# A change to a kernel

A Trainium2 kernel in raw Bass. Each change is traced through the code before it is run; then its result is given, and at the end why.

## The inputs

From the reference program:

~~~python
kernel_name = 'mk_adaln_ffn_d2_seqx_r8_699d55'
~~~

The reference program's inputs, by name, type and shape:

~~~text
x: float32 [128, 32, 512]
itok_B_8_3872: int32 [128]
itok_B_6_15: int32 [128]
L0_cond_log_dt: float32 [32]
L0_cond_C: float32 [32, 64, 2]
L0_cond_log_A_real: float32 [32, 64]
L0_cond_A_imag: float32 [32, 64]
L0_cond_D: float32 [32]
L0_ffn_W_base: float32 [512, 512]
L0_ffn_b_base: float32 [512]
L0_ffn_W_gate: float32 [8, 512]
L0_ffn_W_thr: float32 [512]
L0_ffn_b_thr: float32 [1]
L0_ffn_A_w: float32 [8, 16, 512]
L0_ffn_B_w: float32 [8, 512, 16]
L1_cond_base_weight: float32 [512, 512]
L1_cond_base_bias: float32 [512]
L1_cond_lora_A_w: float32 [32, 16, 512]
L1_cond_lora_B_w: float32 [32, 512, 16]
L1_ffn_gate_w: float32 [1792, 512]
L1_ffn_gate_su: float32 [1792, 4]
L1_ffn_gate_sv: float32 [4, 512]
L1_ffn_up_w: float32 [1792, 512]
L1_ffn_up_su: float32 [1792, 4]
L1_ffn_up_sv: float32 [4, 512]
L1_ffn_down_w: float32 [512, 1792]
L1_ffn_down_su: float32 [512, 4]
L1_ffn_down_sv: float32 [4, 1792]
~~~

## The kernel

This version passes the check below. Parts that the changes do not touch are left out, as marked.

~~~python
from contextlib import ExitStack
import math
import concourse.bass as bass
from concourse import mybir
F32 = mybir.dt.float32
F32R = mybir.dt.float32r
I32 = mybir.dt.int32
U32 = mybir.dt.uint32
ALU = mybir.AluOpType
ACT = mybir.ActivationFunctionType
AX = mybir.AxisListType
P = 128
BATCH, SEQ, DIM = 128, 32, 512
KD = DIM // P
NSTATE = 64
KROW = 640
EXPERTS, RANK0 = 8, 16
AGW = EXPERTS * RANK0 + EXPERTS + 2
ADAPTERS, RANK1 = 32, 16
HID = 1792
CH = HID // P
LR = 4
GW = HID // KD
SC_MOV = (0, HID, 2 * HID)
SC_STAT = (2 * HID + DIM, 2 * HID + 2 * DIM, 2 * HID + 3 * DIM)
SC_ALL = 3 * HID + 3 * DIM
GT = 512
NG = BATCH * SEQ // GT
UT = 256
LA, LC = 16, 32
PH_S, PH_C, PH_Q, NPH = 0, LA + 2, 2 * LA + 2, 2 * LA + 2 + LC
NDEC = LA + LC
HQ = 16
LOG2E = 1.4426950408889634
MAGIC = 12582912.0
LN2_HI, LN2_LO = 0.693359375, -2.12194440e-4
TWO_PI_1 = round(2 * math.pi * 2**9) / 2**9
TWO_PI_2 = 2 * math.pi - TWO_PI_1
HALF_TURN = 0.5 - 2.0**-24
PASSES = ((0, 0), (0, 1), (1, 0))
H_BANK = ((3, 0), (1, 2))
Z_BANK = (((3, 1), (0, 2)), ((2, 2), (3, 2)))
def wait(eng, sem, value):
    if isinstance(value, int) and value <= 0:
        return
    eng.wait_ge(sem, value)
def build(nc, t):
    ctx = ExitStack()
    with ctx:
        def sem(name):
            return ctx.enter_context(nc.semaphore(name))
        def sb(name, shape, dt=F32, scope=ctx):
            return scope.enter_context(nc.sbuf_tensor(name, shape, dt))
        def ps(name, shape, scope):
            return scope.enter_context(nc.psum_tensor(name, shape, F32))
        gate_w = sb("gate_w", [P, KD, HID])
        up_w = sb("up_w", [P, KD, HID])
        down_w = sb("down_w", [P, CH, DIM])
        wstage = sb("wstage", [P, KD, DIM])
        ident = sb("ident", [P, P])
        bias1 = sb("bias1", [P, KD])
        blockmask = sb("blockmask", [P, UT])
        idx_i = sb("idx_i", [P, 2 * NG], I32)
        idx_f = sb("idx_f", [P, 2 * NG])
        idx_u = sb("idx_u", [P, 2 * NG], U32)
        rowid = sb("rowid", [P, 1])
        a_raw = sb("a_raw", [P, DIM])
        b_raw = sb("b_raw", [P, DIM])
        sa = ExitStack()
        base_r = sb("base_r", [P, 2, KD, DIM], F32R, sa)
        ag_raw = sb("ag_raw", [P, KD, AGW], F32, sa)
        ag_r = sb("ag_r", [P, KD, 2, AGW], F32R, sa)
        ag_sum = sb("ag_sum", [P, AGW], F32, sa)
        moeb_raw = sb("moeb_raw", [P, DIM], F32, sa)
        moeb_r = sb("moeb_r", [P, 2, DIM], F32R, sa)
        mask = sb("mask", [P, DIM], F32, sa)
        bias0 = sb("bias0", [P, DIM], F32, sa)
        len_i = sb("len_i", [P, 1], I32, sa)
        len_f = sb("len_f", [P, 1], F32, sa)
        nbthr = sb("nbthr", [P, 2], F32, sa)
        xa = sb("xa", [P, 2, DIM], F32, sa)
        um = sb("um", [P, 2, KD, P], F32, sa)
        ut_r = sb("ut_r", [P, 2, 2, KD, P], F32R, sa)
        small = sb("small", [P, 2, 64], F32, sa)
        hw = sb("hw", [P, P], F32, sa)
        hwt_r = sb("hwt_r", [P, 2, 2, P], F32R, sa)
        scales_r = sb("scales_r", [P, SC_ALL], F32R, sa)
        mask_t = sb("mask_t", [P, KD, P], F32, sa)
        len_row = sb("len_row", [P, P], I32, sa)
        len_rowf = sb("len_rowf", [P, P], F32, sa)
        place = sb("place", [P, KD], F32, sa)
        s4 = ExitStack()
        pack = sb("pack", [P, 6, SEQ], F32, s4)
        mult = sb("mult", [P, NPH], F32, s4)
        offs = sb("offs", [P, 5], F32, s4)
        e_in = sb("e_in", [P, 2, SEQ], F32, s4)
        e_t = sb("e_t", [P, 2, SEQ], F32, s4)
        e_k = sb("e_k", [P, 2, SEQ], F32, s4)
        e_r = sb("e_r", [P, 2, SEQ], F32, s4)
        e_h = sb("e_h", [P, 2, SEQ], F32, s4)
        e_p = sb("e_p", [P, 2, SEQ], I32, s4)
        e_out = sb("e_out", [P, 2, SEQ], F32, s4)
        dpad = sb("dpad", [1, SEQ * LC], F32, s4)
        em1 = sb("em1", [P, SEQ], F32, s4)
        rho = sb("rho", [P, SEQ], F32, s4)
        theta = sb("theta", [P, SEQ], F32, s4)
        theta_h = sb("theta_h", [P, SEQ], F32R, s4)
        turns = sb("turns", [P, SEQ], F32, s4)
        theta_l = sb("theta_l", [P, SEQ], F32, s4)
        cw = sb("cw", [P, 18, SEQ], F32, s4)
        pfac = sb("pfac", [P, SEQ, LA], F32, s4)
        decay = sb("decay", [P, SEQ, NDEC], F32, s4)
        zeros = sb("zeros", [SEQ, 2, P], F32, s4)
        trig = sb("trig", [P, SEQ, NPH], F32, s4)
        GR, GI, INV2 = (cw[:, n, :] for n in (15, 16, 17))
        gate_flat = gate_w[:].rearrange("p k i -> p (k i)")
        ph_t, ph_h, ph_l = (gate_flat[:, n * SEQ * NPH:(n + 1) * SEQ * NPH].rearrange("p (h n) -> p h n", n=NPH)
                            for n in range(3))
        k_r = gate_flat[0:LA, 0:2 * SEQ * LC].rearrange("a (s h c) -> a s h c", s=2, c=LC).bitcast(F32R)
        scales_raw = down_w[:].rearrange("p c n -> p (c n)")[:, 0:SC_ALL]
        s4.close()
        toep = sb("toep", [P, 2, 2, DIM], F32R, sa)
        xr = sb("xr", [P, 2, DIM], F32, sa)
        ym = sb("ym", [P, DIM], F32, sa)
        yt_r = sb("yt_r", [P, 2, 2, KD, P], F32R, sa)
        x1t = sb("x1t", [P, 2, DIM], F32, sa)
        pa = ExitStack()
        ps_y = ps("ps_y", [P, DIM], pa)
        ps_ty = ps("ps_ty", [P, KD, P], pa)
        ps_s = ps("ps_s", [P, DIM], pa)
        ps_th = ps("ps_th", [P, DIM], pa)
        ps_w = [ps(f"ps_w{n}", [P, DIM], pa) for n in range(2)]
        ps_b = [ps(f"ps_b{n}", [P, DIM], pa) for n in range(2)]
        ps_k = [ps_y, ps_b[0]]
        free_banks = (ps_y, ps_ty[:].rearrange("p k n -> p (k n)"))
        pa.close()
        sa.close()
        sB = ExitStack()
        proj_r = sb("proj_r", [P, 2, KD, DIM], F32R, sB)
        at_r = sb("at_r", [P, 2, KD, P], F32R, sB)
        bg_r = sb("bg_r", [P, 2, DIM], F32R, sB)
        hm = sb("hm", [P, UT], F32, sB)
        hm_r = sb("hm_r", [P, 2, 2, UT], F32R, sB)
        xt = sb("xt", [P, 2, DIM], F32, sB)
        xt_r = [sb(f"xt_r{n}", [P, 2, KD, UT], F32R, sB) for n in range(2)]
        z_r = sb("z_r", [P, 2, KD, GT], F32R, sB)
        gate_r = [sb(f"gate_r{n}", [P, 2, KD, P], F32R, sB) for n in range(2)]
        up_r = [sb(f"up_r{n}", [P, 2, KD, P], F32R, sB) for n in range(2)]
        down_r = [sb(f"down_r{n}", [P, 2, DIM], F32R, sB) for n in range(2)]
        silu = sb("silu", [P, GT], F32, sB)
        act32 = sb("act32", [P, GT], F32, sB)
        act_r = [sb(f"act_r{n}", [P, 2, GT], F32R, sB) for n in range(2)]
        res = sb("res", [P, GT // P, DIM], F32, sB)
        pB = ExitStack()
        acc = [ps(f"acc{n}", [P, DIM], pB) for n in range(GT // P)]
        bank = [ps(f"bank{n}", [P, GT], pB) for n in range(4)]
        pB.close()
        sB.close()
        s_par = sem("s4_params_in")
        s_cst = sem("constants_in")
        s_w0 = sem("block0_weights_in")
        s_w0b = sem("block0_small_weights_in")
        s_proj = sem("proj_weights_in")
        s_big = [sem(f"{n}_weights_in") for n in ("up", "down", "gate")]
        s_scl = sem("scales_in")
        s_zero = sem("scales_zeroed")
        s_thi = sem("scales_high")
        s_tsp = sem("scales_split")
        s_wfull = sem("scale_tile_full")
        s_wmul = sem("scale_tile_applied")
        s_step = sem("s4_vector_step")
        s_th = sem("theta_parts")
        s_prod = sem("phase_products")
        s_inv = sem("reciprocal_of_A")
        s_pstep = sem("s4_gpsimd_step")
        s_red = sem("phases_reduced")
        s_sin = sem("sines")
        s_decp = sem("decay_exponents")
        s_dec = sem("decays")
        s_fac = sem("factors")
        s_k = sem("kernels_in_psum")
        s_kh = sem("kernels_high")
        s_ks = sem("kernels_split")
        s_kz = sem("kernel_pad_zeroed")
        s_kout = sem("kernels_in_dram")
        s_whi = sem("block0_weights_high")
        s_wsp = sem("block0_weights_split")
        s_mask = sem("mask_made")
        s_g = sem("s4_coefficients")
        x_in = [sem(f"x_in{n}") for n in range(2)]
        toep_in = [sem(f"toeplitz_in{n}") for n in range(2)]
        xr_in = [sem(f"x_residual_in{n}") for n in range(2)]
        x1_out = [sem(f"x1_out{n}") for n in range(2)]
        um_done = sem("x_masked")
        ut_hi = sem("u_high")
        ut_done = sem("u_split")
        conv_done = sem("conv_done")
        ym_done = sem("y_masked")
        ty_done = sem("y_transposed")
        yt_hi = sem("y_high")
        yt_done = sem("y_split")
        ag_done = sem("lora_and_gates_done")
        ag_copied = sem("lora_and_gates_copied")
        sh_done = sem("gate_logits_shifted")
        ex_done = sem("gate_exps_done")
        g_step = sem("gate_vector_step")
        w_done = sem("expert_weights")
        hw_done = sem("h_weighted")
        thw_done = sem("h_transposed")
        hwt_hi = sem("h_high")
        hwt_done = sem("h_split")
        base_done = sem("base_done")
        moe_done = sem("mixture_done")
        xb_done = sem("residual_and_bias")
        x1_done = sem("x1_made")
        xt_in = sem("x1_tile_in")
        res_in = sem("residual_in")
        out_made = sem("out_made")
        out_out = sem("out_stored")
        idx_ready = sem("row_indices")
        idx_step = sem("row_index_step")
        s_b1 = sem("block1_constants_in")
        a_in = sem("adapter_a_in")
        b_in = sem("adapter_b_in")
        proj_hi = sem("proj_high")
        proj_split = sem("proj_split")
        xt_hi = sem("x1_high")
        xt_split = sem("x1_split")
        at_hi = sem("adapter_a_high")
        at_split = sem("adapter_a_split")
        bg_hi = sem("adapter_b_high")
        bg_split = sem("adapter_b_split")
        hm_made = sem("lora_h_masked")
        hm_hi = sem("lora_h_high")
        hm_split = sem("lora_h_split")
        z_hi = sem("z_high")
        z_split = sem("z_split")
        gate_hi = sem("gate_chunk_high")
        gate_split = sem("gate_chunk_split")
        up_hi = sem("up_chunk_high")
        up_split = sem("up_chunk_split")
        down_hi = sem("down_chunk_high")
        down_split = sem("down_chunk_split")
        silu_done = sem("silu_done")
        mul_done = sem("hidden_made")
        act_hi = sem("hidden_high")
        act_split = sem("hidden_split")
        down_done = sem("down_done")
        tile_done = sem("last_tiles_done")
        tile_made = sem("last_tiles_made")
        full = [sem(f"bank{n}_full") for n in range(4)]
        x_d, out_d = t["x"], t["out"]
        x_t = t["x_t"]
        x1_d = nc.dram_tensor("x1_scratch", (BATCH, SEQ, DIM), F32, kind="Internal").ap()
        k_d = nc.dram_tensor("kernel_scratch", (SEQ, 2, KROW), F32, kind="Internal").ap()
        x1_tok = x1_d.rearrange("b h d -> (b h) d")
        out_tok = out_d.rearrange("b h d -> (b h) d")
        def tile_ops(m, a, q):
            if m == 2:
                return (scales_r[:, SC_STAT[2] + a * P:SC_STAT[2] + (a + 1) * P],
                        scales_r[:, SC_MOV[2]:SC_MOV[2] + DIM], down_w[:, a, :], DIM)
            w = gate_w if m == 0 else up_w
            return (scales_r[:, SC_STAT[m] + a * P:SC_STAT[m] + (a + 1) * P],
                    scales_r[:, bass.ds(q * GW + SC_MOV[m], GW)], w[:, a, bass.ds(q * GW, GW)], GW)
        def position(i, off):
            if isinstance(i, int):
                h = 2 * i + off
                return h, h % 2, h // 2
            return 2 * i + off, off % 2, i + off // 2
        def exists(h):
            return not isinstance(h, int) or 0 <= h < SEQ
        DOWN_TURNS = 4
        def down_tile(c):
            return 2 * KD * KD + c, 2, c, 0
        def phase_a(eng, turn):
            for h in range(-5, 2):
                turn(0, h, [])
            for m, first, end in ((1, 1, 5), (0, 5, 9), (None, 9, SEQ // 2 - 3)):
                with eng.Fori(first, end) as i:
                    for off in range(2):
                        turn(i, off, [] if m is None else
                             [(4 * (i - 1) + 2 * off + j, m, 2 * off + j, i - first) for j in range(2)])
            for n, h in enumerate(range(SEQ - 6, SEQ + 1)):
                turn(0, h, [down_tile(2 * n + j) for j in range(2)] if n < DOWN_TURNS else [])
        def at_chunk(c):
            return (c, c % 2, c // 2) if isinstance(c, int) else c
        def pair(i, first):
            return 2 * i + first, first % 2, i + first // 2
        block = ctx.enter_context(nc.Block())
        @block.sync
        def _(sp):
# ... lines 292 to 295 left out
            sp.dma_start(place[:], t["place"]).then_inc(s_cst, 16)
            sp.dma_start(ident[:], t["ident"]).then_inc(s_cst, 16)
            sp.dma_start(dpad[:], t["d_row"]).then_inc(s_cst, 16)
            sp.dma_start(mask[:], t["iota"].partition_broadcast(P)).then_inc(s_cst, 16)
            sp.dma_start(len_i[:], t["lengths"]).then_inc(s_cst, 16)
            sp.dma_start(nbthr[:, 0:1], t["b_thr"].partition_broadcast(P)).then_inc(s_cst, 16)
            sp.dma_start(bias0[:], t["b_base"].partition_broadcast(P)).then_inc(s_cst, 16)
            def load_x(i, off):
                h, slot, k = position(i, off)
                if exists(h):
                    wait(sp, um_done, h - 1)
                    sp.dma_start(xa[:, slot, :], x_t[bass.ds(h, 1)].rearrange("a p n -> p (a n)")
                                 ).then_inc(x_in[slot], 16)
            sp.dma_start(wstage[:], t["base_wt"].rearrange("(k p) n -> p k n", p=P)).then_inc(s_w0, 16)
            sp.dma_start(ag_raw[:], t["ag_wt"].rearrange("(k p) n -> p k n", p=P)).then_inc(s_w0b, 16)
            sp.dma_start(moeb_raw[:], t["moe_bt"]).then_inc(s_w0b, 16)
            load_x(0, 0)
            load_x(0, 1)
            sp.wait_ge(s_zero, 2)
            for q in range(4):
                sp.dma_start(scales_raw[32 * q:32 * q + LR, :], t["scales"]).then_inc(s_scl, 16)
            sp.dma_start(bias1[:], t["bias1_cols"]).then_inc(s_b1, 16)
            sp.dma_start(blockmask[:], t["blockmask"]).then_inc(s_b1, 16)
            sp.dma_start(idx_i[:], t["adapter_rows"]).then_inc(s_b1, 16)
            sp.dma_start(rowid[:], t["rank_rows"]).then_inc(s_b1, 16)
            sp.wait_ge(s_kz, 1)
            sp.dma_start(k_d[:, :, 0:P - 1], zeros[:, :, 0:P - 1]).then_inc(s_kout, 16)
            def store_kernels(j):
                sp.wait_ge(s_ks, j + 1)
                for part in range(2):
                    dst = bass.AP(tensor=k_d.tensor, offset=j * (SEQ // 2) * 2 * KROW + part * KROW + P - 1,
                                  ap=[[LC, LA], [2 * KROW, SEQ // 2], [1, LC]])
                    sp.dma_start(dst, k_r[:, part, j * SEQ // 2:(j + 1) * SEQ // 2, :].bitcast(F32)
                                 ).then_inc(s_kout, 16)
            store_kernels(0)
            sp.wait_ge(s_kout, 48)
            def load_toep(i, off):
                h, slot, k = position(i, off)
                if exists(h):
                    wait(sp, conv_done, h - 1)
                    src = bass.AP(tensor=k_d.tensor, offset=h * (2 * KROW), ap=[[1, P], [KROW, 2], [1, DIM]])
                    sp.dma_start(toep[:, slot, :, :].bitcast(F32), src).then_inc(toep_in[slot], 16)
            def load_xr(i, off):
                h, slot, k = position(i, off)
                if exists(h):
                    wait(sp, x1_done, h - 1)
                    sp.dma_start(xr[:, slot, :], x_d[:, bass.ds(h, 1), :].rearrange("b a d -> b (a d)")
                                 ).then_inc(xr_in[slot], 16)
            def store_x1(i, off):
                h, slot, k = position(i, off)
                if exists(h):
                    sp.wait_ge(x1_done, h + 1)
                    sp.dma_start(x1_d[:, bass.ds(h, 1), :].rearrange("b a d -> b (a d)"), x1t[:, slot, :]
                                 ).then_inc(x1_out[slot], 16)
            def turn(i, off, _):
                load_toep(i, off + 3)
                if isinstance(i, int) and off == -3:
                    store_kernels(1)
                    sp.wait_ge(s_kout, 80)
                if isinstance(i, int) and off == 0:
                    sp.wait_ge(s_wsp, 2)
                    sp.dma_start(wstage[:], t["proj_wt"].rearrange("(k p) n -> p k n", p=P)).then_inc(s_proj, 16)
                if not (isinstance(i, int) and 2 * i + off + 5 < 2):
                    load_x(i, off + 5)
                load_xr(i, off + 1)
                store_x1(i, off - 1)
            phase_a(sp, turn)
            for slot in range(2):
                sp.wait_ge(x1_out[slot], 16 * (SEQ // 2))
            def load_xt(g, u):
                s = 2 * g + u
                if u:
                    sp.wait_ge(full[1], 10 * g + 1)
                elif not isinstance(g, int) or g:
                    sp.wait_ge(full[1], 10 * g - 8)
                sp.dma_start(xt[:], x1_tok[bass.ds(s * UT, UT), :].rearrange("(t p) d -> p t d", p=P)
                             ).then_inc(xt_in, 16)
            def load_res(g):
                wait(sp, out_out, 16 * g)
                sp.dma_start(res[:], x1_tok[bass.ds(g * GT, GT), :].rearrange("(t p) d -> p t d", p=P)
                             ).then_inc(res_in, 16)
            def store_out(g):
                sp.wait_ge(out_made, g + 2)
                sp.dma_start(out_tok[bass.ds(g * GT, GT), :].rearrange("(t p) d -> p t d", p=P), res[:]
                             ).then_inc(out_out, 16)
            load_xt(0, 0)
            load_xt(0, 1)
            load_xt(1, 0)
            load_res(0)
            load_xt(1, 1)
            store_out(0)
            with sp.Fori(1, NG - 1) as g:
                load_xt(g + 1, 0)
                load_res(g)
                load_xt(g + 1, 1)
                store_out(g)
            load_res(NG - 1)
            for n in range(GT // P):
                sp.wait_ge(tile_made, n + 1)
                sp.dma_start(out_tok[(NG - 1) * GT + n * P:(NG - 1) * GT + (n + 1) * P, :], res[:, n, :]
                             ).then_inc(out_out, 16)
            sp.wait_ge(out_out, 16 * (NG - 1 + GT // P))
        @block.gpsimd
        def _(pool):
            pool.memset(scales_raw[:, 0:SC_STAT[0]], 0.0).then_inc(s_zero, 1)
            pool.wait_ge(s_par, 48)
            pool.wait_ge(s_th, 1)
            def times(v, n0, n1, h0=0, h1=SEQ):
                return (v[:, h0:h1].unsqueeze(2).to_broadcast([P, h1 - h0, n1 - n0]),
                        mult[:, n0:n1].unsqueeze(1).to_broadcast([P, h1 - h0, n1 - n0]), ALU.mult)
            for q in range(SEQ // HQ):
                h0, h1 = q * HQ, (q + 1) * HQ
                pool.tensor_tensor(ph_h[:, h0:h1], *times(theta_h[:].bitcast(F32), 0, NPH, h0, h1)).then_inc(s_prod, 1)
                pool.tensor_tensor(ph_l[:, h0:h1], *times(theta_l, 0, NPH, h0, h1)).then_inc(s_prod, 1)
            pool.tensor_tensor(decay[:, :, 0:LA], *times(rho, PH_S, PH_S + LA))
            pool.tensor_tensor(decay[:, :, LA:NDEC], *times(rho, PH_Q, NPH)).then_inc(s_decp, 1)
            psteps = [0]
            def pstep(ins):
                psteps[0] += 1
                ins.then_inc(s_pstep, 1)
                pool.wait_ge(s_pstep, psteps[0])
            pool.wait_ge(s_inv, 1)
            CR, CA, CB, CC, CD = (cw[:, n, :] for n in range(5))
            ci, ea, ai = pack[:, 4, :], e_out[:, 0, :], pack[:, 2, :]
            pool.tensor_tensor(CA, ci, ai, ALU.mult)
            pool.tensor_tensor(CD, ci, ea, ALU.mult)
            pstep(pool.tensor_tensor(CR, pack[:, 3, :], pack[:, 5, :], ALU.mult))
            pool.tensor_tensor(CB, CR, ea, ALU.mult)
            pstep(pool.tensor_tensor(CC, CR, ai, ALU.mult))
            pool.tensor_tensor(CA, CA, CB, ALU.subtract)
            pstep(pool.tensor_tensor(CC, CC, CD, ALU.add))
            pool.tensor_tensor(GR, CA, INV2, ALU.mult)
            pool.tensor_tensor(GI, CC, INV2, ALU.mult).then_inc(s_g, 1)
            pool.wait_ge(s_dec, 1)
            pool.wait_ge(s_sin, SEQ // HQ)
            pool.tensor_tensor(decay[:, :, LA:NDEC], decay[:, :, LA:NDEC], trig[:, :, PH_Q:NPH], ALU.mult
                               ).then_inc(s_fac, 1)
            pool.memset(zeros[:], 0.0).then_inc(s_kz, 1)
            pool.wait_ge(s_mask, 1)
            def mask_x(i, off):
                h, slot, k = position(i, off)
                if exists(h):
                    wait(pool, ut_done, h - 1)
                    pool.wait_ge(x_in[slot], 16 * (k + 1))
                    pool.tensor_tensor(um[:, slot], xa[:, slot].rearrange("p (j b) -> p j b", b=P), mask_t[:],
                                       ALU.mult).then_inc(um_done, 1)
            mask_x(0, 0)
            mask_x(0, 1)
            pool.wait_ge(s_cst, 16 * 8)
            pieces = []
            for m in (1, 0, 2):
                nm, ns = (DIM, HID) if m == 2 else (HID, DIM)
                pieces += [(SC_MOV[m], nm, 32, 64), (SC_MOV[m], nm, 96, 128), (SC_STAT[m], ns, 64, 128)]
            def low_scales(n, masked):
                n0, width, p0, p1 = pieces[n]
                pool.wait_ge(s_thi, 3)
                wait(pool, s_tsp, n)
                pool.wait_ge(um_done, masked)
                whole = scales_raw[p0:p1, n0:n0 + width]
                part = scales_r[p0:p1, n0:n0 + width]
                pool.tensor_tensor(part, whole, part.bitcast(F32), ALU.subtract).then_inc(s_tsp, 1)
                pool.wait_ge(s_tsp, n + 1)
            def add_bias(i, off):
                h, slot, k = position(i, off)
                if exists(h):
                    pool.wait_ge(xr_in[slot], 16 * (k + 1))
                    pool.tensor_tensor(xr[:, slot, :], xr[:, slot, :], bias0[:], ALU.add).then_inc(xb_done, 1)
            def turn(i, off, _):
                early = isinstance(i, int) and 2 * i + off < 2
                if not (early and 2 * i + off + 4 < 2):
                    mask_x(i, off + 4)
                if early:
                    h = 2 * i + off
                    for n in [h + 5] if h < 1 else (6, 7, 8):
                        low_scales(n, max(2, h + 5))
                add_bias(i, off)
            phase_a(pool, turn)
            pool.wait_ge(idx_ready, 1)
            for s in range(2 * NG):
                g, u = divmod(s, 2)
                row = bass.IndirectOffsetOnAxis(ap=idx_u[:, s:s + 1], axis=0)
                if s:
                    pool.wait_ge(full[2], 10 * g + 1 if u else 10 * g - 8)
                pool.indirect_dma_start(a_raw[:], None, t["lora_a"], row).then_inc(a_in, 16)
                wait(pool, bg_split, s)
                pool.indirect_dma_start(b_raw[:], None, t["lora_b"], row).then_inc(b_in, 16)
        @block.scalar
        def _(act):
            def high(out, in_):
                return act.activation(out, in_, ACT.Copy)
# ... lines 486 to 489 left out
            def high_scales(n):
                act.wait_ge(s_scl, 64)
                n0, n1 = (0, *SC_MOV[1:], SC_ALL)[n:n + 2]
                high(scales_r[:, n0:n1], scales_raw[:, n0:n1]).then_inc(s_thi, 1)
# ... lines 494 to 510 left out
            def u_high(i, off):
                h, slot, k = position(i, off)
                if exists(h):
                    act.wait_ge(um_done, h + 1)
                    wait(act, conv_done, h - 1)
                    high(ut_r[:, slot, 0], um[:, slot]).then_inc(ut_hi, 1)
# ... lines 517 to 523 left out
            def turn(i, off, tiles):
                h, slot, _ = position(i, off)
                p, pslot, _ = position(i, off - 1)
                if exists(p):
                    act.wait_ge(thw_done, p + 1)
                    wait(act, moe_done, p - 1)
                    high(hwt_r[:, pslot, 0], ps_th[:, 0:P]).then_inc(hwt_hi, 1)
                if not (isinstance(i, int) and 2 * i + off + 3 < 2):
                    u_high(i, off + 3)
                if exists(h):
                    act.wait_ge(ag_done, h + 1)
                    wait(act, hw_done, h)
                    act.activation(ag_sum[:], ps_s[:, AGW:2 * AGW], ACT.Copy).then_inc(ag_copied, 1)
                    sm = small[:, slot]
                    act.wait_ge(sh_done, h + 1)
                    act.activation(sm[:, 16:24], sm[:, 8:16], ACT.Exp, accum_out=sm[:, 1:2])
                    act.activation(sm[:, 2:3], ag_sum[:, EXPERTS * RANK0 + EXPERTS:EXPERTS * RANK0 + EXPERTS + 1],
                                   ACT.Exp, bias=nbthr[:, 1:2], scale=-1.0).then_inc(ex_done, 1)
                n, nslot, _ = position(i, off + 1)
                if exists(n):
                    act.wait_ge(ty_done, n + 1)
                    wait(act, base_done, n - 1)
                    high(yt_r[:, nslot, 0], ps_ty[:]).then_inc(yt_hi, 1)
                if isinstance(i, int) and -2 <= off <= 1:
                    k = off + 2
                    act.wait_ge(s_kout, 80)
                    act.dma_start(gate_w[:, k, :], t["gate_wt"][k * P:(k + 1) * P, :]).then_inc(s_big[0], 16)
                if tiles and tiles[0][1] == 1 and off == 0:
                    q = tiles[0][3]
                    act.wait_ge(s_tsp, 9)
                    act.dma_start(down_w[:, :, bass.ds(q * P, P)],
                                  t["down_wt"].rearrange("(c p) n -> p c n", p=P)[:, :, bass.ds(q * P, P)]
                                  ).then_inc(s_big[2], 16)
            phase_a(act, turn)
# ... lines 558 to 560 left out
            def split_gu(c):
                c, slot, _ = at_chunk(c)
                high(gate_r[slot][:, 0], gate_w[:, :, bass.ds(c * P, P)]).then_inc(gate_hi, 1)
                high(up_r[slot][:, 0], up_w[:, :, bass.ds(c * P, P)]).then_inc(up_hi, 1)
            def unit_in(g, u):
                for j in range(2):
                    act.wait_ge(full[j], 10 * g + u + 1)
                    high(xt_r[u][:, 0, 2 * j:2 * j + 2, :], bank[j][:].rearrange("p (k n) -> p k n", k=2)
                         ).then_inc(xt_hi, 1)
                act.wait_ge(full[2], 10 * g + u + 1)
                high(at_r[:, 0], bank[2][:].rearrange("p (k n) -> p k n", k=KD)).then_inc(at_hi, 1)
            def unit_b(g, u):
                if u:
                    b, n = Z_BANK[0][1]
                    act.wait_ge(full[b], 10 * g + n + 1)
                act.wait_ge(b_in, 16 * (2 * g + u + 1))
                high(bg_r[:, 0], b_raw[:]).then_inc(bg_hi, 1)
            def unit_h(g, u):
                act.wait_ge(hm_made, 2 * g + u + 1)
                high(hm_r[:, u, 0], hm[:]).then_inc(hm_hi, 1)
            def unit_z(g, u, j):
                b, n = Z_BANK[u][j]
                act.wait_ge(full[b], 10 * g + n + 1)
                for o in range(2):
                    k = 2 * j + o
                    last = act.activation(z_r[:, 0, k, u * UT:(u + 1) * UT], bank[b][:, o * UT:(o + 1) * UT],
                                          ACT.Identity, bias=bias1[:, k:k + 1])
                last.then_inc(z_hi, 1)
            def chunk(g, c, nxt, mid=None):
                cc, slot, k = at_chunk(c)
                n = CH * g + cc
                act.wait_ge(down_done, n + 1)
                high(down_r[slot][:, 0], down_w[:, bass.ds(cc, 1), :].rearrange("p a d -> p (a d)")
                     ).then_inc(down_hi, 1)
                act.wait_ge(full[2 * slot], 10 * g + 4 + k)
# ... lines 596 to 600 left out
                high(act_r[slot][:, 0], act32[:]).then_inc(act_hi, 1)
                if nxt is not None:
                    split_gu(nxt)
            def group(g, last):
                with act.Fori(0, CH // 2 - 1) as i:
                    chunk(g, pair(i, 0), pair(i, 2))
                    chunk(g, pair(i, 1), pair(i, 3))
                if last:
                    chunk(g, CH - 2, None)
                    chunk(g, CH - 1, None)
                    return
                chunk(g, CH - 2, 0)
                chunk(g, CH - 1, 1, mid=lambda: unit_in(g + 1, 0))
                unit_rest(g + 1)
            def unit_rest(g, mid=None):
                unit_b(g, 0)
                unit_h(g, 0)
                unit_in(g, 1)
                if mid:
                    mid()
                unit_z(g, 0, 0)
                unit_h(g, 1)
                unit_b(g, 1)
                unit_z(g, 0, 1)
                unit_z(g, 1, 0)
                unit_z(g, 1, 1)
# ... lines 627 to 633 left out
        def _(dve):
            def low(out, whole, high_):
                return dve.tensor_tensor(out, whole, high_.bitcast(F32), ALU.subtract)
# ... lines 637 to 641 left out
            def step(ins):
                steps[0] += 1
                ins.then_inc(s_step, 1)
                dve.wait_ge(s_step, steps[0])
            def expm1(n, x):
                T, K, R, H, PW = (v[:, 0:n] for v in (e_t, e_k, e_r, e_h, e_p))
                step(dve.tensor_scalar(e_in[:, 0:n], x, -87.0, 88.0, ALU.max, ALU.min))
                x = e_in[:, 0:n]
                step(dve.tensor_scalar(T, x, LOG2E, MAGIC + 127.0, ALU.mult, ALU.add))
                step(dve.tensor_scalar(K, T, -(MAGIC + 127.0), None, ALU.add))
                step(dve.tensor_single_scalar(PW, T.bitcast(I32), 23, op=ALU.logical_shift_left))
                step(dve.scalar_tensor_tensor(R, K, -LN2_HI, x, ALU.mult, ALU.add))
                step(dve.scalar_tensor_tensor(R, K, -LN2_LO, R, ALU.mult, ALU.add))
                step(dve.tensor_scalar(H, R, 1.0 / 5040, None, ALU.mult))
                for c in (1.0 / 720, 1.0 / 120, 1.0 / 24, 1.0 / 6, 0.5, 1.0):
                    step(dve.scalar_tensor_tensor(H, H, c, R, ALU.add, ALU.mult))
# ... lines 658 to 672 left out
            for q in range(SEQ // HQ):
                hs = slice(q * HQ, (q + 1) * HQ)
                T, H, L = ph_t[:, hs], ph_h[:, hs], ph_l[:, hs]
# ... lines 676 to 733 left out
            def u_low(i, off):
                h, slot, k = position(i, off)
                if exists(h):
                    dve.wait_ge(ut_hi, h + 1)
                    low(ut_r[:, slot, 1], um[:, slot], ut_r[:, slot, 0]).then_inc(ut_done, 1)
# ... lines 739 to 754 left out
            def apply_scales(tile, banks=ps_w):
                n, m, a, q = tile
                _, _, w, width = tile_ops(m, a, q)
                dve.wait_ge(s_big[m], 16 if m == 1 else 64)
                dve.wait_ge(s_wfull, n + 1)
                dve.tensor_tensor(w, w, banks[a % 2][:, 0:width], ALU.mult).then_inc(s_wmul, 1)
            GS = 9
            def turn(i, off, tiles):
# ... lines 763 to 767 left out
                if exists(h):
# ... lines 769 to 771 left out
                    def gstep(ins):
                        done[0] += 1
                        ins.then_inc(g_step, 1)
                        dve.wait_ge(g_step, GS * h + done[0])
                    dve.wait_ge(ag_copied, h + 1)
                    gstep(dve.tensor_tensor(ag_sum[:], ag_sum[:], ps_s[:, 0:AGW], ALU.add))
                    gstep(dve.tensor_reduce(sm[:, 0:1], ag_sum[:, e0:e0 + EXPERTS], AX.X, ALU.max))
                    dve.tensor_scalar(sm[:, 8:16], ag_sum[:, e0:e0 + EXPERTS], sm[:, 0:1], None, ALU.subtract
                                      ).then_inc(sh_done, 1)
                if not (isinstance(i, int) and 2 * i + off + 3 < 2):
                    u_low(i, off + 3)
                if exists(h):
# ... lines 784 to 797 left out
                    dve.tensor_tensor(hw[:].rearrange("p (e r) -> p e r", r=RANK0),
                                      ag_sum[:, 0:e0].rearrange("p (e r) -> p e r", r=RANK0),
                                      sm[:, 32:40].unsqueeze(2).to_broadcast([P, EXPERTS, RANK0]), ALU.mult
                                      ).then_inc(hw_done, 1)
# ... lines 802 to 805 left out
                if exists(p):
                    dve.wait_ge(moe_done, p + 1)
                    dve.wait_ge(xb_done, p + 1)
                    wait(dve, x1_out[pslot], 16 * pk)
                    dve.tensor_tensor(x1t[:, pslot, :], ps_b[pslot][:], xr[:, pslot, :], ALU.add
                                      ).then_inc(x1_done, 1)
                if tiles:
                    apply_scales(tiles[0])
# ... lines 814 to 816 left out
                if exists(v):
                    dve.wait_ge(conv_done, v + 1)
                    wait(dve, ty_done, v)
                    dve.tensor_tensor(ym[:], ps_y[:], mask[:], ALU.mult).then_inc(ym_done, 1)
            phase_a(dve, turn)
            for c in range(2 * DOWN_TURNS, CH):
# ... lines 823 to 825 left out
            def split_gu(c, n):
                c, slot, _ = at_chunk(c)
                dve.wait_ge(gate_hi, n + 1)
                low(gate_r[slot][:, 1], gate_w[:, :, bass.ds(c * P, P)], gate_r[slot][:, 0]).then_inc(gate_split, 1)
                dve.wait_ge(up_hi, n + 1)
                low(up_r[slot][:, 1], up_w[:, :, bass.ds(c * P, P)], up_r[slot][:, 0]).then_inc(up_split, 1)
            def unit_in(g, u):
                s = 2 * g + u
                for j in range(2):
                    dve.wait_ge(xt_hi, 2 * s + j + 1)
                    low(xt_r[u][:, 1, 2 * j:2 * j + 2, :], bank[j][:].rearrange("p (k n) -> p k n", k=2),
                        xt_r[u][:, 0, 2 * j:2 * j + 2, :]).then_inc(xt_split, 1)
                dve.wait_ge(at_hi, s + 1)
                low(at_r[:, 1], bank[2][:].rearrange("p (k n) -> p k n", k=KD), at_r[:, 0]).then_inc(at_split, 1)
            def unit_b(g, u):
                s = 2 * g + u
                dve.wait_ge(bg_hi, s + 1)
                low(bg_r[:, 1], b_raw[:], bg_r[:, 0]).then_inc(bg_split, 1)
            def unit_h(g, u):
                b, n = H_BANK[u]
                dve.wait_ge(full[b], 10 * g + n + 1)
                dve.tensor_tensor(hm[:], bank[b][:, 0:UT], blockmask[:], ALU.mult).then_inc(hm_made, 1)
                dve.wait_ge(hm_hi, 2 * g + u + 1)
                low(hm_r[:, u, 1], hm[:], hm_r[:, u, 0]).then_inc(hm_split, 1)
            def unit_z(g, u, j):
                b, n = Z_BANK[u][j]
                dve.wait_ge(z_hi, 4 * g + 2 * u + j + 1)
                for o in range(2):
                    k = 2 * j + o
                    last = dve.scalar_tensor_tensor(z_r[:, 1, k, u * UT:(u + 1) * UT],
                                                    bank[b][:, o * UT:(o + 1) * UT], bias1[:, k:k + 1],
                                                    z_r[:, 0, k, u * UT:(u + 1) * UT].bitcast(F32),
                                                    ALU.add, ALU.subtract)
                last.then_inc(z_split, 1)
            def chunk(g, c, nxt, mid=None):
                cc, slot, k = at_chunk(c)
                n = CH * g + cc
                dve.wait_ge(down_hi, n + 1)
                low(down_r[slot][:, 1], down_w[:, bass.ds(cc, 1), :].rearrange("p a d -> p (a d)"),
                    down_r[slot][:, 0]).then_inc(down_split, 1)
                dve.wait_ge(silu_done, n + 1)
# ... lines 867 to 872 left out
                low(act_r[slot][:, 1], act32[:], act_r[slot][:, 0]).then_inc(act_split, 1)
                if nxt is not None:
                    split_gu(nxt, n + 2)
            def evacuate_last():
                dve.wait_ge(res_in, 16 * NG)
                for n in range(GT // P):
                    dve.wait_ge(tile_done, n + 1)
                    dve.tensor_tensor(res[:, n, :], acc[n][:], res[:, n, :], ALU.add).then_inc(tile_made, 1)
            def evacuate(g):
                dve.wait_ge(down_done, CH * (g + 1) + 2)
                dve.wait_ge(res_in, 16 * (g + 1))
                for n in range(GT // P):
                    last = dve.tensor_tensor(res[:, n, :], acc[n][:], res[:, n, :], ALU.add)
                last.then_inc(out_made, 1)
            def unit_rest(g, mid=None):
                unit_b(g, 0)
                unit_h(g, 0)
                unit_in(g, 1)
                if mid:
                    mid()
                unit_z(g, 0, 0)
                unit_h(g, 1)
                unit_b(g, 1)
                unit_z(g, 0, 1)
                unit_z(g, 1, 0)
                unit_z(g, 1, 1)
# ... lines 899 to 915 left out
            group(NG - 1, True)
        @block.tensor
        def _(pe):
            pe.sem_inc(down_done, 2)
            pe.sem_inc(s_wmul, 2)
            def split3(out, w, x, start=True, stop=True):
                n, total = 0, len(w) * len(PASSES)
                for wk, xk in zip(w, x):
                    for a, b in PASSES:
                        last = pe.matmul(out, wk[a], xk[b], start=start and n == 0, stop=stop and n == total - 1)
                        n += 1
                return last
            def keep_busy(bank_, n):
                for _ in range(n):
                    pe.transpose(bank_[:, 0:P], ident[:], ident[:])
# ... lines 931 to 936 left out
                for hh in range(SEQ // 2):
                    h = j * SEQ // 2 + hh
                    last = pe.matmul(ps_k[j][0:LA, hh * LC:(hh + 1) * LC], pfac[:, h, :], decay[:, h, LA:NDEC],
                                     start=False, stop=hh == SEQ // 2 - 1)
                last.then_inc(s_k, 1)
            def scale_tile(tile, banks=ps_w):
                n, m, a, q = tile
                lhs, rhs, _, width = tile_ops(m, a, q)
                pe.wait_ge(s_tsp, (6, 3, 9)[m])
                pe.wait_ge(s_wmul, n + 1)
                pe.matmul(banks[a % 2][:, 0:width], lhs, rhs, start=True, stop=True).then_inc(s_wfull, 1)
            keep_busy(ps_w[0], 24)
            def turn(i, off, tiles):
                h, slot, k = position(i, off)
                p, pslot, _ = position(i, off - 1)
                n, nslot, _ = position(i, off + 1)
                v, vslot, vk = position(i, off + 2)
                yt = [[yt_r[:, slot, part, j, :] for part in range(2)] for j in range(KD)]
                if exists(h):
                    if isinstance(h, int) and h == 0:
                        pe.wait_ge(s_wsp, 2)
                    pe.wait_ge(yt_done, h + 1)
                    wait(pe, hw_done, h)
                    for j in range(KD):
                        pe.matmul(ps_s[:, 0:2 * AGW], yt[j][0], ag_r[:, j].rearrange("p s n -> p (s n)"),
                                  start=j == 0, stop=False)
                        last = pe.matmul(ps_s[:, 0:AGW], yt[j][1], ag_r[:, j, 0], start=False, stop=j == KD - 1)
                    last.then_inc(ag_done, 1)
                    wait(pe, x1_done, h - 1)
                    base = [[base_r[:, part, j, :] for part in range(2)] for j in range(KD)]
                    split3(ps_b[slot][:], yt[0:2], base[0:2], stop=False)
                if exists(p):
                    pe.wait_ge(hwt_done, p + 1)
                    split3(ps_b[pslot][:], [[hwt_r[:, pslot, part, :] for part in range(2)]],
                           [[moeb_r[:, part, :] for part in range(2)]], start=False).then_inc(moe_done, 1)
                if tiles:
                    scale_tile(tiles[0])
                if exists(n):
                    pe.wait_ge(ym_done, n + 1)
                    wait(pe, yt_done, n)
                    for j in range(KD):
                        last = pe.transpose(ps_ty[:, j, :], ym[:, j * P:(j + 1) * P], ident[:])
                    last.then_inc(ty_done, 1)
                if exists(h):
                    split3(ps_b[slot][:], yt[2:4], base[2:4], start=False, stop=False).then_inc(base_done, 1)
                if tiles:
                    scale_tile(tiles[1])
                if exists(v):
                    pe.wait_ge(ut_done, v + 1)
                    pe.wait_ge(toep_in[vslot], 16 * (vk + 1))
                    wait(pe, ym_done, v)
                    for j in range(KD):
                        last = split3(ps_y[:, j * P:DIM], [[ut_r[:, vslot, part, j, :] for part in range(2)]],
                                      [[toep[:, vslot, part, 0:DIM - j * P] for part in range(2)]],
                                      start=j == 0, stop=j == KD - 1)
                    last.then_inc(conv_done, 1)
                if exists(h):
                    pe.wait_ge(hw_done, h + 1)
                    wait(pe, hwt_done, h)
                    pe.transpose(ps_th[:, 0:P], hw[:], ident[:]).then_inc(thw_done, 1)
            phase_a(pe, turn)
            for c in range(2 * DOWN_TURNS, CH):
                scale_tile(down_tile(c), free_banks)
            def unit_in(g, u):
                s = 2 * g + u
                pe.wait_ge(xt_in, 16 * (s + 1))
                for j in range(2):
                    if u:
                        pe.wait_ge(xt_split, 4 * g + 1 + j)
                    elif j == 0:
                        wait(pe, silu_done, CH * g - 1)
                    else:
                        wait(pe, mul_done, CH * g)
                    for kk in range(2):
                        k = 2 * j + kk
                        for tt in range(2):
                            last = pe.transpose(bank[j][:, kk * UT + tt * P:kk * UT + (tt + 1) * P],
                                                xt[:, tt, k * P:(k + 1) * P], ident[:])
                    last.then_inc(full[j], 1)
                pe.wait_ge(a_in, 16 * (s + 1))
                if u:
                    pe.wait_ge(at_split, 2 * g + 1)
                else:
                    wait(pe, silu_done, CH * g)
                for k in range(KD):
                    last = pe.transpose(bank[2][:, k * P:(k + 1) * P], a_raw[:, k * P:(k + 1) * P], ident[:])
                last.then_inc(full[2], 1)
            def unit_h(g, u):
                b, _ = H_BANK[u]
                pe.wait_ge(xt_split, 4 * g + 2 * u + 2)
                pe.wait_ge(at_split, 2 * g + u + 1)
                if not u:
                    wait(pe, mul_done, CH * g + 1)
                split3(bank[b][:, 0:UT], [[at_r[:, part, k, :] for part in range(2)] for k in range(KD)],
                       [[xt_r[u][:, part, k, :] for part in range(2)] for k in range(KD)]).then_inc(full[b], 1)
            def unit_z(g, u, j):
                b, _ = Z_BANK[u][j]
                if (u, j) == (0, 0):
                    pe.wait_ge(hm_made, 2 * g + 1)
                elif (u, j) == (0, 1):
                    pe.wait_ge(xt_split, 4 * g + 3)
                elif (u, j) == (1, 0):
                    pe.wait_ge(at_split, 2 * g + 2)
                else:
                    pe.wait_ge(z_split, 4 * g + 1)
                for o in range(2):
                    c = 2 * j + o
                    out = bank[b][:, o * UT:(o + 1) * UT]
                    split3(out, [[proj_r[:, part, k, c * P:(c + 1) * P] for part in range(2)] for k in range(KD)],
                           [[xt_r[u][:, part, k, :] for part in range(2)] for k in range(KD)], stop=False)
                    if j == 0 and o == 0:
                        pe.wait_ge(hm_split, 2 * g + u + 1)
                        pe.wait_ge(bg_split, 2 * g + u + 1)
                    last = split3(out, [[bg_r[:, part, c * P:(c + 1) * P] for part in range(2)]],
                                  [[hm_r[:, u, part, :] for part in range(2)]], start=False)
                last.then_inc(full[b], 1)
            def gate_up(g, c):
                cc, slot, _ = at_chunk(c)
                n = CH * g + cc
                z = [[z_r[:, part, k, :] for part in range(2)] for k in range(KD)]
                for w, split, b, before in ((gate_r, gate_split, 2 * slot, silu_done),
                                            (up_r, up_split, 2 * slot + 1, mul_done)):
                    pe.wait_ge(split, n + 1)
                    if isinstance(c, int) and c == 0 and w is gate_r:
                        pe.wait_ge(z_split, 4 * g + 3)
                        ws = [[w[slot][:, part, k, :] for part in range(2)] for k in range(KD)]
                        split3(bank[b][:], ws[0:2], z[0:2], stop=False)
                        pe.wait_ge(z_split, 4 * g + 4)
                        split3(bank[b][:], ws[2:4], z[2:4], start=False).then_inc(full[b], 1)
                        continue
                    if isinstance(c, int) and c < 2:
                        pe.wait_ge(z_split, 4 * g + 4)
                        pe.wait_ge(hm_made, 2 * g + 2)
                    else:
                        pe.wait_ge(before, n - 1 if before is silu_done else n)
                    last = split3(bank[b][:], [[w[slot][:, part, k, :] for part in range(2)] for k in range(KD)], z)
                    last.then_inc(full[b], 1)
            def down(g, c, final=False):
# ... lines 1075 to 1077 left out
                pe.wait_ge(act_split, n + 2)
                if isinstance(c, int) and c == 0:
                    pe.wait_ge(out_made, g + 1)
                for tt in range(GT // P):
                    last = split3(acc[tt][:], [[act_r[slot][:, part, tt * P:(tt + 1) * P] for part in range(2)]],
                                  [[down_r[slot][:, part, :] for part in range(2)]],
                                  start=isinstance(c, int) and c == 0, stop=isinstance(c, int) and c == CH - 1)
                    if final:
                        last.then_inc(tile_done, 1)
                if not final:
                    last.then_inc(down_done, 1)
            def group(g, last):
# ... lines 1090 to 1108 left out
            def unit_rest(g):
                unit_h(g, 0)
                unit_in(g, 1)
                if isinstance(g, int) and g == 0:
                    pe.wait_ge(proj_split, 1)
                unit_z(g, 0, 0)
                unit_h(g, 1)
                unit_z(g, 0, 1)
                unit_z(g, 1, 0)
                unit_z(g, 1, 1)
# ... lines 1119 to 1124 left out
def kernel(**inputs):
# ... lines 1126 to 1129 left out
    def con(v):
        return np.ascontiguousarray(v)
    def both(v):
        return np.concatenate([v.T, v.T], axis=0)
# ... lines 1134 to 1184 left out
    for name, v in data.items():
        v = np.ascontiguousarray(v)
        arrays[f"in_{name}"] = v
        t[name] = nc.dram_tensor(f"in_{name}", v.shape, mybir.dt.from_np(v.dtype), kind="ExternalInput").ap()
    t["out"] = nc.dram_tensor("out_x", (BATCH, SEQ, DIM), F32, kind="ExternalOutput").ap()
# ... lines 1190 to 1193 left out
~~~

## The check

Each version is built for the chip and then run in the instruction-level simulator with its race detector on. The run must end, and the outputs must be finite and agree with the reference within bounds. A version can fail by a data race, a semaphore race, a deadlock, NaN or inf, wrong values, a read of memory that it has not written, or a refusal by the build. The simulator fills memory that was never written with NaN and refuses most reads of bytes that still belong to an earlier tile.

## Change 1, to the kernel above

~~~diff
--- before.py
+++ after.py
@@ -70,7 +70,6 @@
         base_r = sb("base_r", [P, 2, KD, DIM], F32R, sa)
         ag_raw = sb("ag_raw", [P, KD, AGW], F32, sa)
         ag_r = sb("ag_r", [P, KD, 2, AGW], F32R, sa)
-        ag_sum = sb("ag_sum", [P, AGW], F32, sa)
         moeb_raw = sb("moeb_raw", [P, DIM], F32, sa)
         moeb_r = sb("moeb_r", [P, 2, DIM], F32R, sa)
         mask = sb("mask", [P, DIM], F32, sa)
@@ -84,6 +83,7 @@
         small = sb("small", [P, 2, 64], F32, sa)
         hw = sb("hw", [P, P], F32, sa)
         hwt_r = sb("hwt_r", [P, 2, 2, P], F32R, sa)
+        ag_sum = sb("ag_sum", [P, AGW], F32, sa)
         scales_r = sb("scales_r", [P, SC_ALL], F32R, sa)
         mask_t = sb("mask_t", [P, KD, P], F32, sa)
         len_row = sb("len_row", [P, P], I32, sa)
@@ -213,6 +213,7 @@
         moe_done = sem("mixture_done")
         xb_done = sem("residual_and_bias")
         x1_done = sem("x1_made")
+        xt_first = sem("first_x1_tile_in")
         xt_in = sem("x1_tile_in")
         res_in = sem("residual_in")
         out_made = sem("out_made")
@@ -358,8 +359,23 @@
                 if not (isinstance(i, int) and 2 * i + off + 5 < 2):
                     load_x(i, off + 5)
                 load_xr(i, off + 1)
-                store_x1(i, off - 1)
+                if not (isinstance(i, int) and off == SEQ):
+                    store_x1(i, off - 1)
             phase_a(sp, turn)
+            per = P // SEQ
+            sp.wait_ge(x1_out[0], 16 * (SEQ // 2))
+            sp.wait_ge(x1_out[1], 16 * (SEQ // 2 - 1))
+            sp.wait_ge(ym_done, SEQ)
+            sp.wait_ge(xb_done, SEQ)
+            for k in range(per):
+                src = x1_d[0:2 * per].rearrange("(t k) h d -> k h t d", k=per)
+                sp.dma_start(xt[k * SEQ:(k + 1) * SEQ - 1, :, :], src[k, 0:SEQ - 1]).then_inc(xt_first, 16)
+            sp.wait_ge(x1_done, SEQ)
+            for tt in range(2):
+                last_rows = bass.AP(tensor=xt[:].tensor, offset=(SEQ - 1) * 2 * DIM + tt * DIM,
+                                    ap=[[SEQ * 2 * DIM, per], [1, DIM]])
+                sp.dma_start(last_rows, x1t[tt * per:(tt + 1) * per, (SEQ - 1) % 2, :]).then_inc(xt_first, 16)
+            store_x1(0, SEQ - 1)
             for slot in range(2):
                 sp.wait_ge(x1_out[slot], 16 * (SEQ // 2))
             def load_xt(g, u):
@@ -378,7 +394,6 @@
                 sp.wait_ge(out_made, g + 2)
                 sp.dma_start(out_tok[bass.ds(g * GT, GT), :].rearrange("(t p) d -> p t d", p=P), res[:]
                              ).then_inc(out_out, 16)
-            load_xt(0, 0)
             load_xt(0, 1)
             load_xt(1, 0)
             load_res(0)
@@ -999,7 +1014,10 @@
                 scale_tile(down_tile(c), free_banks)
             def unit_in(g, u):
                 s = 2 * g + u
-                pe.wait_ge(xt_in, 16 * (s + 1))
+                if isinstance(s, int) and s == 0:
+                    pe.wait_ge(xt_first, 16 * (P // SEQ + 2))
+                else:
+                    pe.wait_ge(xt_in, 16 * s)
                 for j in range(2):
                     if u:
                         pe.wait_ge(xt_split, 4 * g + 1 + j)
~~~

### Trace

1. The hunks in order.
 - `ag_sum` moves from after `ag_r` to after `hwt_r`. The SBUF offsets of `moeb_raw` through `hwt_r` fall by 576 bytes (`ag_sum` padded to 32 bytes).
 - A semaphore `xt_first` is added.
 - The last `store_x1` is taken out of the last `turn`. After `phase_a`, four DMAs fill `xt` from `x1_d` and two from `x1t`, then `store_x1(0, SEQ - 1)` runs.
 - `load_xt(0, 0)` is removed.
 - PE's `unit_in` waits on `xt_first` for s = 0 and on `xt_in >= 16 * s` otherwise.

2. Where does `xt` lie? Region sB starts where sa started. In bytes: `proj_r` 16384, `at_r` 4096, `bg_r` 4096, `hm` 1024, `hm_r` 4096, so `xt` occupies 29696 to 33792.
 The new sa layout: `base_r` ends at 16384, `ag_raw` at 18592, `ag_r` at 23008, `moeb_raw` at 25056, `moeb_r` at 29152, `mask` at 31200, `bias0` at 33248, then `len_i`, `len_f` and `nbthr`, each padded to 32 bytes, up to 33344, then `xa` to 37440.
 So `xt` covers part of `mask`, all of `bias0`, the lengths, `nbthr`, and the first 448 bytes of `xa` slot 0. At the old place of `ag_sum`, `moeb_r` would have ended at 29728, 32 bytes inside `xt`; PE still reads `moeb_r` for h = 31. The move removes that overlap. Padding of the small tensors to 32 bytes does not bring it back.

3. Are the covered tensors dead when the first `xt` DMA is issued?
 - `mask`: last read by `dve.tensor_tensor(ym[:], ps_y[:], mask[:], ALU.mult).then_inc(ym_done, 1)` at v = 31. Closed by `sp.wait_ge(ym_done, SEQ)`.
 - `bias0`: last read by `add_bias` at h = 31. Closed by `sp.wait_ge(xb_done, SEQ)`.
 - `xa`: read by `mask_x`, which raises `um_done`; ACT and DVE split, PE waits on `ut_done`, DVE waits on `conv_done` and raises `ym_done`. The 32nd `ym_done` therefore follows every read of `xa`.
 - `len_i` and `len_f` belong to mask making before the loop.

4. `nbthr[:, 1:2]` is the awkward one: ACT reads it in turn 31 as the bias of the second `Exp`, and no new wait names `ex_done`. Can that read be outstanding?
 The first new wait is `x1_out[0] >= 256`, which includes the store of h = 30. That store was issued after `x1_done >= 31`. DVE raises the 31st `x1_done` in turn 31, and in that turn the gate arithmetic for h = 31, ending in `hw`, comes before the `x1t` addition for p = 30.
 The softmax part in between is left out (lines 784 to 797). The printed `hw` uses `sm[:, 32:40]`, expert weights that come after the exponentials ACT signals with `ex_done`; the exact wait line is unseen. On that dependence the `nbthr` read is finished before SP passes, and later ACT turns do not read it again.

5. Do the four DRAM loads read finished rows? `x1_out[0] >= 256` means all 16 even h, 0 to 30. `x1_out[1] >= 240` means 15 odd h, 1 to 29.
 The 16th odd store cannot fill in for an earlier one: `phase_a` ends with `turn(0, 32, [])`, where `off == SEQ` skips `store_x1(0, 31)`. The loads read h = 0 to 30 only, so every row has landed.

6. Indexing. Token row t*128 + p has b = 4t + p//32 and h = p%32.
 `"(t k) h d -> k h t d"` with k = 4 gives b = 4t + k, and `src[k, 0:31]` is [31, 2, 512]. The destination `xt[32k:32k + 31]` is [31, 2, 512]. For k = 1, h = 5, t = 1: b = 5, partition 37, column block 1, as required.
 The last rows: offset 31*1024 + tt*512, step 32*1024, count 4, gives partitions 31, 63, 95 and 127. The source `x1t[4tt:4tt + 4, 1, :]` is b = 4tt + k at h = 31, and slot 31 % 2 = 1. The values match, and all 128 partitions are written.

7. Is the hand-built destination legal? It steps 32 partitions in dim 0. The Trainium skill's SBUF page demands a one-row step for compute engines. Its DMA page objects to non-leading dims that step partitions, since the partition comes from dim 0. Here only dim 0 steps partitions, and the contiguous 512 elements stay in the 1024-element row. Its legality in the builder is not shown by a line; the pattern itself breaks neither rule.
 The six writes are unordered among themselves, but they cover disjoint bytes: the first four exclude partitions 31, 63, 95 and 127, and the last two take different 512-column halves.

8. `x1t` slot 1 is written for h = 31 before its read: `sp.wait_ge(x1_done, SEQ)` stands ahead of the last-row DMAs. Is it overwritten during the reads? No later turn makes another `x1t`.
 In sB, `res` spans about 103424 to 111616 and `x1t` about 106536 to 110632, so `load_res(0)` overwrites it. Before that, SP waits for both `x1_out` at 256, and `load_xt(0, 1)` waits `full[1] >= 1`. PE raises that only after `xt_first >= 96`, all six DMAs. Both readers of `x1t` are therefore finished.

9. `store_x1(0, 31)` writes `x1_d` at h = 31 while the first loads may still read `x1_d`. Those loads stop at h = 30, so the bytes are disjoint. `load_xt(0, 1)` and `load_res(0)` come after the retained `x1_out` waits and see row 31.

10. Counts. `xt_first` gets 4 + 2 completions, 96 = `16 * (P // SEQ + 2)`. `xt_in` now first rises at s = 1: 16, then 32 at s = 2, which is `16 * s`. Symbolic g takes the else branch with s at least 2. PE's first calls are in left-out lines; the integer test on g = 0 in `unit_rest` agrees with integer treatment of the first group.

11. Does phase B start too early? PE's `unit_in(0, 0)` needs 96 on `xt_first`, hence `x1_done >= 32`. The 32nd addition follows the last mixture matmul, so conv, gates and `ps_b` use are over. `bank[0]` and `bank[1]` are the former `ps_w` banks; DVE's reads of them for down tiles occur in turns 26 to 29, before its turn 32. `xt_r[1]` now covers 448 bytes of `small`, and `z_r` covers the rest of `small`, `hw` and `ag_sum`; their writers follow `full`, after all of phase A.

12. Can SP block itself? `xb_done` 32 needs `load_xr(31)`, issued in turn 30. `ym_done` 32 does not need the delayed store. `x1_done` 32 needs `x1_out[1] >= 240`, already met. No wait depends on a later SP instruction.

13. No fault is found. The riskiest new access is the early write of `xt` over `nbthr`, `mask`, `bias0` and `xa`; `sp.wait_ge(ym_done, SEQ)`, `sp.wait_ge(xb_done, SEQ)` and the `x1_out[0]` wait close it, the last through the left-out gate lines. The 32-partition step is the remaining doubt. The forecast is a pass.

Verdict before the run: it passes the check (chance of passing: 84 in 100).

### Result

The version passed the check.

## Why change 1 passed

A near version failed with a data race:

~~~text
RaceCondition: Single-core race (core 0)
WRITE(xt) without proper synchronization with prior op READ(moeb_r) which is PE instruction #1403, but this WRITE is only synchronized with PE instructions through #1394. The current op is SDMA packets on HWDGE queue of SP (qSPDynamicHW) engines 0 (#155 on engine 0).
Prior Instruction I-3722 :  PE Matmult out=[dt.float32@ps_b1_set:[[512, 128], [1, 512]]] in=[dt.float32r@moeb_r_set+512:[[1024, 128], [1, 512]], dt.float32r@hwt_r_set+256:[[512, 128], [1, 128]]] start_tensor_calc=False stop_tensor_calc=False tile_size=(128, 128) tile_position=(0, 0) 
[cut]
~~~

From that version to this one:

~~~diff
--- before.py
+++ after.py
@@ -71,5 +71,4 @@
         ag_raw = sb("ag_raw", [P, KD, AGW], F32, sa)
         ag_r = sb("ag_r", [P, KD, 2, AGW], F32R, sa)
-        ag_sum = sb("ag_sum", [P, AGW], F32, sa)
         moeb_raw = sb("moeb_raw", [P, DIM], F32, sa)
         moeb_r = sb("moeb_r", [P, 2, DIM], F32R, sa)
@@ -85,4 +84,5 @@
         hw = sb("hw", [P, P], F32, sa)
         hwt_r = sb("hwt_r", [P, 2, 2, P], F32R, sa)
+        ag_sum = sb("ag_sum", [P, AGW], F32, sa)
         scales_r = sb("scales_r", [P, SC_ALL], F32R, sa)
         mask_t = sb("mask_t", [P, KD, P], F32, sa)
~~~

The likeliest break was the four early DMAs into `xt`, issued after `sp.wait_ge(xb_done, SEQ)` but before `sp.wait_ge(x1_done, SEQ)`. PE may then still be running the h = 31 mixture matmul. `xt` occupies bytes 29696 to 33792 of the region that sa and sB share.

With `ag_sum` (552 bytes, padded to 576) ahead of `moeb_raw`, `moeb_r` ends at 29728, so `xt` overlaps its last 32 bytes. The move puts that end at 29152, 544 bytes below `xt`. The moved line `ag_sum = sb("ag_sum", [P, AGW], F32, sa)` after `hwt_r` keeps it right.

The near version's message fits. WRITE(xt) is synchronized with PE only through #1394, while #1403 reads `moeb_r_set+512`, the second part, into `ps_b1_set` with `hwt_r_set+256`. That is slot 1, h = 31.

Of the other covered buffers, `mask` and `xa` are closed by `sp.wait_ge(ym_done, SEQ)`, `bias0` by the `xb_done` wait, and `nbthr` by the `x1_out[0]` wait through gate lines partly left out. Deciding rule, from the message: a write that reuses a buffer's bytes needs an ordered end of the earlier reads. The layout arithmetic is from the code. A chip run of either version: not run.

The trace in hindsight. Step 2 decided it: its 32-byte overlap at the old place, with "PE still reads `moeb_r` for h = 31", is the pair that the near version's message names. Recounted, 29728, 29696 and 29152 all hold, as do 96 on `xt_first` and 240 on `x1_out[1]`.

The pass settles, for the checker, the doubt in step 7 about the 32-partition step of the hand-built destination, and the `nbthr` ordering in step 4. Step 4 rested on left-out gate lines, step 3 on unseen mask-making lines for `len_i` and `len_f`, and step 10 partly on unseen first calls on PE.

To carry over. When a DMA into a buffer of a reused region is issued earlier, add up both layouts in bytes and, for each old tensor it covers, find the wait that orders the last read. A 32-byte overlap with an operand still being read is a race.
